# A change to a kernel

A Trainium2 kernel in Tile for eight cores. Each change is traced through the code before it is run; then its result is given, and at the end why.

## The reference

~~~python
import numpy as np
import jax
import jax.numpy as jnp
def _softmax(x, axis=-1):
    return jax.nn.softmax(x, axis=axis)
def _gelu(x):
    return jax.nn.gelu(x, approximate=True)
def _silu(x):
    return jax.nn.silu(x)
def _sigmoid(x):
    return jax.nn.sigmoid(x)
def _layernorm(x, axis=-1, eps=1e-05):
    m = jnp.mean(x, axis=axis, keepdims=True)
    v = jnp.var(x, axis=axis, keepdims=True)
    return (x - m) / jnp.sqrt(v + eps)
def _scatter_add(tgt, idx, src, axis=0):
    return tgt.at[idx].add(src)
def _segment_sum(src, seg, n):
    return jax.ops.segment_sum(src, seg, n)
kernel_name = 'mk_prb_d1_jaxref_r8_8ea115'
def setup_float32(seed: int=0):
    np.random.seed(seed)
    _w = jnp.asarray
    def _L0_attn_setup():
        import jax, jax.numpy as jnp
        import numpy as np
        N_EMBD = 128
        N_HEAD = 16
        HEAD_DIM = N_EMBD // N_HEAD
        LATENT_DIM = N_EMBD // 2
        B, T = (4, 256)
        key = jax.random.key(0)
        ks = jax.random.split(key, 5)
        def init(k, fan_in, fan_out):
            bound = 1.0 / np.sqrt(fan_in)
            return jax.random.uniform(k, (fan_in, fan_out), jnp.float32, -bound, bound)
        return {'x': jax.random.normal(ks[0], (B, T, N_EMBD), jnp.float32), 'Wc_down': init(ks[1], N_EMBD, LATENT_DIM), 'Wq_up': init(ks[2], LATENT_DIM, N_EMBD), 'Wkv_up': init(ks[3], LATENT_DIM, 2 * HEAD_DIM), 'Wc_proj': init(ks[4], N_EMBD, N_EMBD)}
    _L0_attn_in = _L0_attn_setup()
    def _L0_ffn_setup():
        import jax, jax.numpy as jnp
        import numpy as np
        B, S, D, F, E, NS, K = (2, 128, 128, 512, 8, 8, 2)
        FS = F // NS
        key = jax.random.key(0)
        ks = jax.random.split(key, 8)
        scale = 0.02
        return {'hidden_states': jax.random.normal(ks[0], (B, S, D), jnp.float32), 'gate_W': jax.random.normal(ks[1], (E, D), jnp.float32) * scale, 'w1_e': jax.random.normal(ks[2], (E, D, F), jnp.float32) * scale, 'w3_e': jax.random.normal(ks[3], (E, D, F), jnp.float32) * scale, 'w2_e': jax.random.normal(ks[4], (E, F, D), jnp.float32) * scale, 'w1_s': jax.random.normal(ks[5], (NS, D, FS), jnp.float32) * scale, 'w3_s': jax.random.normal(ks[6], (NS, D, FS), jnp.float32) * scale, 'w2_s': jax.random.normal(ks[7], (NS, FS, D), jnp.float32) * scale}
    _L0_ffn_in = _L0_ffn_setup()
    _d = {'L0_attn_x': _L0_attn_in['x'], 'L0_attn_Wc_down': _L0_attn_in['Wc_down'], 'L0_attn_Wq_up': _L0_attn_in['Wq_up'], 'L0_attn_Wkv_up': _L0_attn_in['Wkv_up'], 'L0_attn_Wc_proj': _L0_attn_in['Wc_proj'], 'L0_ffn_gate_W': _L0_ffn_in['gate_W'], 'L0_ffn_w1_e': _L0_ffn_in['w1_e'], 'L0_ffn_w3_e': _L0_ffn_in['w3_e'], 'L0_ffn_w2_e': _L0_ffn_in['w2_e'], 'L0_ffn_w1_s': _L0_ffn_in['w1_s'], 'L0_ffn_w3_s': _L0_ffn_in['w3_s'], 'L0_ffn_w2_s': _L0_ffn_in['w2_s']}
    _x0 = _d['L0_attn_x']
    _d['L0_attn_x'] = jax.random.normal(jax.random.fold_in(jax.random.key(0), 1), (8, 512, 128), dtype=_x0.dtype)
    del _x0
    return _d
def reference_float32(L0_attn_x, L0_attn_Wc_down, L0_attn_Wq_up, L0_attn_Wkv_up, L0_attn_Wc_proj, L0_ffn_gate_W, L0_ffn_w1_e, L0_ffn_w3_e, L0_ffn_w2_e, L0_ffn_w1_s, L0_ffn_w3_s, L0_ffn_w2_s):
    def _L0_attn_ref(x, Wc_down, Wq_up, Wkv_up, Wc_proj):
        import jax, jax.numpy as jnp
        import numpy as np
        N_EMBD = 128
        N_HEAD = 16
        HEAD_DIM = N_EMBD // N_HEAD
        LATENT_DIM = N_EMBD // 2
        B, T = (4, 256)
        Bsz, Tlen, C = x.shape
        latent = x @ Wc_down
        q = (latent @ Wq_up).reshape(Bsz, Tlen, N_HEAD, HEAD_DIM)
        kv = latent @ Wkv_up
        k, v = (kv[..., :HEAD_DIM], kv[..., HEAD_DIM:])
        scale = 1.0 / np.sqrt(HEAD_DIM)
        att = jnp.einsum('bthd,bsd->bhts', q, k) * scale
        causal = jnp.tril(jnp.ones((Tlen, Tlen), dtype=bool))
        att = jnp.where(causal[None, None], att, -jnp.inf)
        att = jax.nn.softmax(att, axis=-1)
        y = jnp.einsum('bhts,bsd->bthd', att, v).reshape(Bsz, Tlen, C)
        return y @ Wc_proj
    def _L0_ffn_ref(hidden_states, gate_W, w1_e, w3_e, w2_e, w1_s, w3_s, w2_s):
        import jax, jax.numpy as jnp
        import numpy as np
        B, S, D, F, E, NS, K = (2, 128, 128, 512, 8, 8, 2)
        FS = F // NS
        b, s, d = hidden_states.shape
        e = gate_W.shape[0]
        flat = hidden_states.reshape(-1, d)
        T = flat.shape[0]
        logits = (flat @ gate_W.T).astype(jnp.float32)
        probs = jax.nn.softmax(logits, axis=-1)
        top_v, top_i = jax.lax.top_k(probs, K)
        gates = jnp.zeros((T, e), probs.dtype).at[jnp.arange(T)[:, None], top_i].set(top_v)
        g = jax.nn.silu(jnp.einsum('td,edf->etf', flat, w1_e))
        u = jnp.einsum('td,edf->etf', flat, w3_e)
        out_e = jnp.einsum('etf,efd->etd', g * u, w2_e)
        routed = jnp.einsum('te,etd->td', gates, out_e).reshape(b, s, d)
        gs = jax.nn.silu(jnp.einsum('bsd,ndf->nbsf', hidden_states, w1_s))
        us = jnp.einsum('bsd,ndf->nbsf', hidden_states, w3_s)
        shared = jnp.einsum('nbsf,nfd->bsd', gs * us, w2_s) / w1_s.shape[0]
        alpha = 0.5
        return alpha * shared + (1.0 - alpha) * routed
    x = L0_attn_x
    xn = _layernorm(x, axis=-1)
    x = x + _L0_attn_ref(xn, L0_attn_Wc_down, L0_attn_Wq_up, L0_attn_Wkv_up, L0_attn_Wc_proj) + _L0_ffn_ref(xn, L0_ffn_gate_W, L0_ffn_w1_e, L0_ffn_w3_e, L0_ffn_w2_e, L0_ffn_w1_s, L0_ffn_w3_s, L0_ffn_w2_s)
    return x
_drawn_inputs = setup_float32
def setup_float32(seed=0):
    import zlib
    import numpy as np
    out = dict(_drawn_inputs(seed))
    spreads = {}
    factors = {'L0_attn_Wc_down': 2.803,
     'L0_attn_Wq_up': 8.0,
     'L0_attn_Wkv_up': 2.872,
     'L0_attn_Wc_proj': 2.883,
     'L0_ffn_gate_W': 8.0,
     'L0_ffn_w1_e': 8.0,
     'L0_ffn_w3_e': 8.0,
     'L0_ffn_w2_e': 8.0,
     'L0_ffn_w1_s': 8.0,
     'L0_ffn_w3_s': 8.0,
     'L0_ffn_w2_s': 8.0}
    for name, (base, spread) in spreads.items():
        noise = np.random.default_rng([zlib.crc32(name.encode()), seed]).standard_normal(out[name].shape)
        drawn = base * np.exp(spread * noise) if base else spread * noise
        out[name] = jnp.asarray(drawn.astype(out[name].dtype))
    for name, factor in factors.items():
        out[name] = (out[name] * factor).astype(out[name].dtype)
    return out
def setup_inputs():
    return {k: jnp.asarray(v).astype(jnp.bfloat16) for k, v in setup_float32(0).items()}
def reference(**inputs):
    out = reference_float32(**{k: v.astype(jnp.float32) for k, v in inputs.items()})
    return jax.tree.map(lambda v: v.astype(jnp.bfloat16), out)
~~~

## The kernel

This version passes the check below.

~~~python
import numpy as np
import ml_dtypes
import concourse.bass as bass
import concourse.tile as tile
from concourse import mybir
F32 = mybir.dt.float32
BF = mybir.dt.bfloat16
ALU = mybir.AluOpType
ACTF = mybir.ActivationFunctionType
AX = mybir.AxisListType
CAP = 64
NS = 32
SHIFT = 55.0
SCALE = float(1.0 / np.sqrt(8.0))
def input_shard_spec():
    return {"L0_attn_x": (("core_a", "core_b", "hbm"), None, None)}
def _consts():
    p = np.arange(128)
    c = {}
    c["ident"] = np.eye(128)
    c["kmask"] = (p[:, None] // 8 == np.arange(16)[None, :]).astype(np.float64)
    s = np.arange(NS)
    c["cmask"] = np.where(s[None, :] > p[:, None], -1e30, 0.0)
    c["tri"] = (p[:, None] < p[None, :]).astype(np.float64)
    c["iota"] = np.tile(np.arange(1, CAP + 1), (128, 1))
    c["kone"] = np.tile(((p % 32 == 16) | (p % 32 == 17)).astype(np.float64)[None, :], (128, 1))
    names = list(c)
    offs, o = {}, 0
    for n in names:
        offs[n] = (o, c[n].shape[1])
        o += c[n].shape[1]
    b = np.concatenate([c[n] for n in names], axis=1).astype(ml_dtypes.bfloat16)
    f = np.zeros((128, 2), np.float32)
    f[:, 0] = np.where((p % 32 >= 8) & (p % 32 < 16), -1.0, 0.0)
    f[:, 1] = 1e-5
    return b, f, offs
def kernel(tc, ins, outs):
    nc = tc.nc
    x = ins["L0_attn_x"]
    wd, wq, wkv, wp = (ins["L0_attn_" + n] for n in ("Wc_down", "Wq_up", "Wkv_up", "Wc_proj"))
    gw = ins["L0_ffn_gate_W"]
    w1, w3, w2 = (ins["L0_ffn_" + n] for n in ("w1_e", "w3_e", "w2_e"))
    w1s, w3s, w2s = (ins["L0_ffn_" + n] for n in ("w1_s", "w3_s", "w2_s"))
    out = outs[0]
    cb, cf, offs = _consts()
    cb_d = nc.inline_tensor(cb, name="cb")
    cf_d = nc.inline_tensor(cf, name="cf")
    from contextlib import ExitStack
    es = ExitStack()
    with es:
        cp = es.enter_context(tc.sbuf_pool(name="cp", bufs=1))
        wk = es.enter_context(tc.sbuf_pool(name="wk", bufs=2))
        pp = es.enter_context(tc.sbuf_pool(name="pp", bufs=3))
        ps = es.enter_context(tc.psum_pool(name="ps", bufs=4))
        def m(shape=(128, 512), dt=F32):
            return ps.tile(list(shape), dt, tag="m", name="m")
        def big(shape):
            return ps.tile(list(shape), F32, tag="s2", name="s2", bufs=2)
        x_sb = cp.tile([128, 4, 128], BF, name="x_sb")
        nc.sync.dma_start(out=x_sb[:], in_=x[0].rearrange("(p i) d -> p i d", i=4))
        cbs = cp.tile([128, cb.shape[1]], BF, name="cbs")
        nc.sync.dma_start(out=cbs[:], in_=cb_d[:, :])
        wd_sb = cp.tile([128, 64], BF, name="wd_sb")
        nc.sync.dma_start(out=wd_sb[:], in_=wd[:, :])
        C = {n: cbs[:, o:o + w] for n, (o, w) in offs.items()}
        cfs = cp.tile([128, 2], F32, name="cfs")
        nc.sync.dma_start(out=cfs[:], in_=cf_d[:, :])
        wqkv = cp.tile([64, 144], BF, name="wqkv")
        nc.scalar.dma_start(out=wqkv[:, 0:128], in_=wq[:, :])
        nc.scalar.dma_start(out=wqkv[:, 128:144], in_=wkv[:, :])
        gw_sb = cp.tile([8, 128], BF, name="gw_sb")
        w1s_sb = cp.tile([128, 8, 64], BF, name="w1s_sb")
        w3s_sb = cp.tile([128, 8, 64], BF, name="w3s_sb")
        nc.sync.dma_start(out=w1s_sb[:], in_=w1s.rearrange("n d f -> d n f"))
        nc.sync.dma_start(out=w3s_sb[:], in_=w3s.rearrange("n d f -> d n f"))
        nc.sync.dma_start(out=gw_sb[:], in_=gw[:, :])
        w2s_sb = cp.tile([128, 4, 128], BF, name="w2s_sb")
        nc.sync.dma_start(out=w2s_sb[:], in_=w2s.rearrange("n f d -> (n f) d").rearrange("(p o) d -> p o d", o=4))
        wp_sb = cp.tile([128, 128], BF, name="wp_sb")
        nc.sync.dma_start(out=wp_sb[:], in_=wp[:, :])
        w1_sb = cp.tile([128, 8, 512], BF, name="w1_sb")
        w3_sb = cp.tile([128, 8, 512], BF, name="w3_sb")
        w2_sb = cp.tile([128, 8, 4, 128], BF, name="w2_sb")
        for q in range(4):
            e0, e1 = 2 * q, 2 * q + 2
            nc.sync.dma_start(out=w1_sb[:, e0:e1, :], in_=w1[e0:e1].rearrange("e d f -> d e f"))
            nc.sync.dma_start(out=w3_sb[:, e0:e1, :], in_=w3[e0:e1].rearrange("e d f -> d e f"))
        for q in range(4):
            e0, e1 = 2 * q, 2 * q + 2
            nc.sync.dma_start(out=w2_sb[:, e0:e1, :, :], in_=w2[e0:e1].rearrange("e (p o) d -> p e o d", o=4))
        eps = cp.tile([128, 1], F32, name="eps")
        nc.gpsimd.memset(eps[:], 1e-5)
        scr = cp.tile([128, 2], F32, name="scr")
        nc.vector.memset(scr[:], 1.0)
        nc.scalar.activation(out=scr[:, 0:1], in_=scr[:, 1:2], func=ACTF.Sqrt)
        dummy = cp.tile([128, 512], BF, name="dummy")
        nc.vector.memset(dummy[:], 0.0)
        ones = cp.tile([128, 128], BF, name="ones")
        nc.gpsimd.memset(ones[:], 1.0)
        one = cp.tile([1, 512], BF, name="one")
        nc.vector.memset(one[:], 1.0)
        warm = m()
        for _ in range(9):
            nc.tensor.matmul(warm[:], lhsT=dummy[:, 0:128], rhs=dummy[:], start=True, stop=True)
        negm = cp.tile([128, 4, 16, 32], BF, name="negm")
        nc.gpsimd.memset(negm[:], 0.0)
        nc.gpsimd.memset(negm[:, :, :, 17], -184.0)
        wqst = cp.tile([128, 2, 4, 4, 32], BF, name="wqst")
        nc.vector.memset(wqst[:], 0.0)
        wkst = cp.tile([128, 2, 4, 32], BF, name="wkst")
        nc.vector.memset(wkst[:], 0.0)
        kpad = cp.tile([128, 4, 512], BF, name="kpad")
        nc.gpsimd.memset(kpad[:], 0.0)
        va = cp.tile([128, 4, 9], BF, name="va")
        nc.gpsimd.memset(va[:], 1.0)
        st = cp.tile([128, 4, 6], F32, name="st")
        mv = cp.tile([128, 4, 2], F32, name="mv")
        for i in range(4):
            nc.vector.bn_stats(out=st[:, i, :], in_=x_sb[:, i, :])
        for i in range(4):
            nc.vector.bn_aggr(out=mv[:, i, :], in_=st[:, i, :])
        rstd = cp.tile([128, 4], F32, name="rstd")
        std = cp.tile([128, 4], F32, name="std")
        nc.scalar.activation(out=std[:], in_=mv[:, :, 1], func=ACTF.Sqrt, bias=eps[:], scale=1.0)
        nc.vector.reciprocal(rstd[:], std[:])
        def warmup(n, w=512):
            for _ in range(n):
                nc.tensor.matmul(warm[:, 0:w], lhsT=dummy[:, 0:128], rhs=dummy[:, 0:w], start=True, stop=True)
        wdT_ps = m((64, 128), BF)
        nc.tensor.transpose(wdT_ps[:], wd_sb[:], C["ident"])
        wdT = cp.tile([64, 128], BF, name="wdT")
        nc.scalar.copy(wdT[:], wdT_ps[:])
        warmup(4, 256)
        xnb = cp.tile([128, 4, 128], BF, name="xnb")
        xh = cp.tile([128, 512], BF, name="xh")
        xhp = xh[:].rearrange("c (p i) -> c i p", i=4)
        xts = []
        for ii in range(2):
            xt_ps = m((128, 2, 128), BF)
            xts.append(xt_ps)
            for i in (2 * ii, 2 * ii + 1):
                nc.vector.tensor_scalar(xnb[:, i, :], x_sb[:, i, :], mv[:, i, 0:1], rstd[:, i:i + 1], op0=ALU.subtract, op1=ALU.mult)
                nc.tensor.transpose(xt_ps[:, i % 2, :], xnb[:, i, :], C["ident"])
        warmup(2, 256)
        wf_ps = m((128, 144))
        nc.tensor.matmul(wf_ps[:], lhsT=wdT[:], rhs=wqkv[:], start=True, stop=True)
        wf = cp.tile([128, 2, 144], BF, name="wf")
        nc.scalar.copy(wf[:, 0, :], wf_ps[:])
        wkrep = cp.tile([128, 16, 8], BF, name="wkrep")
        nc.scalar.copy(wkrep[:], wf[:, 0, None, 128:136].to_broadcast([128, 16, 8]))
        for ii in range(2):
            nc.scalar.copy(xhp[:, 2 * ii:2 * ii + 2, :], xts[ii][:])
        q_ps = m()
        nc.tensor.matmul(q_ps[:], lhsT=wf[:, 0, 0:128], rhs=xh[:], start=True, stop=True)
        kr_ps = m((128, NS))
        nc.tensor.matmul(kr_ps[:], lhsT=wkrep[:].rearrange("l h d -> l (h d)"), rhs=xh[:, 0:NS], start=True, stop=True)
        qt = cp.tile([128, 512], BF, name="qt")
        nc.scalar.copy(qt[:], q_ps[:])
        kbd = cp.tile([128, 16, NS], BF, name="kbd")
        nc.vector.tensor_tensor(kbd[:], C["kmask"][:, :, None].to_broadcast([128, 16, NS]),
                                kr_ps[:, None, :].to_broadcast([128, 16, NS]), op=ALU.mult)
        qa = cp.tile([128, 4, 512], BF, name="qa")
        kk = cp.tile([128, 512], BF, name="kk")
        nc.vector.tensor_tensor(wf[:, 1, :], wf_ps[:], wf[:, 0, :], op=ALU.subtract)
        for z in range(2):
            for r in range(2):
                nc.vector.tensor_copy(wkst[:, z, :, 8 * r:8 * r + 8], wf[:, z, None, 128:136].to_broadcast([128, 4, 8]))
                nc.gpsimd.tensor_copy(wqst[:, z, :, :, 8 * r:8 * r + 8], wf[:, z, 0:128].rearrange("l (g j d) -> l g j d", g=4, j=4))
        warmup(3)
        def sample(g):
            sm = m((128, 4, 4, NS))
            for i in range(4):
                nc.tensor.matmul(sm[:, i, :, :], lhsT=qt[:, i * 128:(i + 1) * 128], rhs=kbd[:, 4 * g:4 * g + 4, :], start=True, stop=(i > 0))
                if i == 0:
                    nc.tensor.matmul(sm[:, 0, :, :], lhsT=C["ident"], rhs=C["cmask"][:, None, :].to_broadcast([128, 4, NS]), start=False, stop=True)
            nc.vector.tensor_reduce(out=negm[:, :, 4 * g:4 * g + 4, 16], in_=sm[:], axis=AX.X, op=ALU.max, negate=True)
        def stack(g):
            qg = m()
            for z in range(2):
                nc.tensor.matmul(qg[:], lhsT=wqst[:, z, g, :, :].rearrange("l j c -> l (j c)"), rhs=xh[:], start=(z == 0), stop=False)
            for i in range(4):
                nc.tensor.matmul(qg[:, i * 128:(i + 1) * 128], lhsT=negm[:, i, 4 * g:4 * g + 4, :].rearrange("p j c -> p (j c)"),
                                 rhs=C["ident"], start=False, stop=(i == 3))
            nc.scalar.copy(qa[:, g, :], qg[:])
        sample(0)
        k_ps = big((128, 2, 512))[:, 0, :]
        for z in range(2):
            nc.tensor.matmul(k_ps, lhsT=wkst[:, z, :, :].rearrange("l j c -> l (j c)"), rhs=xh[:], start=(z == 0), stop=False)
        nc.tensor.matmul(k_ps, lhsT=C["kone"][0:1, :], rhs=one[:], start=False, stop=True)
        kh = cp.tile([128, 512], BF, name="kh")
        nc.scalar.copy(kh[:], k_ps)
        nc.scalar.activation(out=scr[:, 0:1], in_=kh[:, 0:1], func=ACTF.Exp)
        warmup(2)
        stack(0)
        nc.vector.scalar_tensor_tensor(kk[:], kh[:], cfs[:, 0:1], k_ps, op0=ALU.mult, op1=ALU.add)
        for j in range(4):
            r = slice(32 * j, 32 * j + 32)
            nc.vector.tensor_copy(kpad[r, j, :], kk[r, :])
        hs = cp.tile([128, 4, 512], BF, name="hs")
        w1f = w1s_sb[:].rearrange("d n f -> d (n f)").rearrange("d (p o) -> d p o", o=4)
        w3f = w3s_sb[:].rearrange("d n f -> d (n f)").rearrange("d (p o) -> d p o", o=4)
        def shared():
            for o in range(4):
                gp, up_ = m(), m()
                nc.tensor.matmul(gp[:], lhsT=w1f[:, :, o], rhs=xh[:], start=True, stop=True)
                nc.tensor.matmul(up_[:], lhsT=w3f[:, :, o], rhs=xh[:], start=True, stop=True)
                th = wk.tile([128, 512], BF, tag="sg", name="sg")
                nc.scalar.activation(out=th[:], in_=gp[:], func=ACTF.Tanh, scale=0.5)
                t = wk.tile([128, 512], BF, tag="st", name="st")
                nc.vector.scalar_tensor_tensor(t[:], th[:], 1.0, gp[:], op0=ALU.add, op1=ALU.mult)
                nc.vector.scalar_tensor_tensor(hs[:, o, :], t[:], 0.03125, up_[:], op0=ALU.mult, op1=ALU.mult)
                yield
        yt = cp.tile([128, 4, 128], BF, name="yt")
        rla = cp.tile([128, 4, 4, 4], F32, name="rla")
        probs = {}
        def scores(g):
            pa, pb = [], []
            probs[g] = (pa, pb, [])
            def score(dst, j, b, t0):
                n = dst.shape[-1]
                nc.tensor.matmul(dst, lhsT=kpad[:, j, b * 128:(b + 1) * 128], rhs=qa[:, g, t0:t0 + n], start=True, stop=True)
            for jp in range(2):
                for kind in range(2):
                    s2 = big((128, 2, 512))
                    for jj in range(2):
                        j = 2 * jp + jj
                        if kind == 0:
                            score(s2[:, jj, :], j, 0, 0)
                        else:
                            score(s2[:, jj, 0:384], j, 1, 128)
                            score(s2[:, jj, 384:512], j, 3, 384)
                    p = pp.tile([128, 2, 512], BF, tag="pa%d" % kind, name="p", bufs=4)
                    nc.scalar.activation(out=p[:], in_=s2[:], func=ACTF.Exp, scale=SCALE)
                    for a in ((0,) if kind == 0 else (0, 384)):
                        nc.gpsimd.affine_select(out=p[:, :, a:a + 128], in_=p[:, :, a:a + 128], compare_op=ALU.is_ge, fill=0.0, base=0,
                                                pattern=[[0, 2], [1, 128]], channel_multiplier=-1)
                    (pa if kind == 0 else pb).append(p)
                    yield
            s2 = big((128, 4, 256))
            for j in range(4):
                score(s2[:, j, :], j, 2, 256)
            pc = pp.tile([128, 4, 256], BF, tag="pc", name="pc", bufs=2)
            nc.scalar.activation(out=pc[:], in_=s2[:], func=ACTF.Exp, scale=SCALE)
            nc.gpsimd.affine_select(out=pc[:, :, 0:128], in_=pc[:, :, 0:128], compare_op=ALU.is_ge, fill=0.0, base=0,
                                    pattern=[[0, 4], [1, 128]], channel_multiplier=-1)
            probs[g][2].append(pc)
            yield
        def attend(g):
            pa, pb, pcs = probs.pop(g)
            y = m((128, 4, 4, 9))
            for j in range(4):
                A, B = pa[j // 2][:, j % 2, :], pb[j // 2][:, j % 2, :]
                for i in range(4):
                    for b in range(i + 1):
                        if b == 0:
                            w = A[:, i * 128:(i + 1) * 128]
                        elif b == 1:
                            w = B[:, (i - 1) * 128:i * 128]
                        elif b == 2:
                            w = pcs[0][:, j, (i - 2) * 128:(i - 1) * 128]
                        else:
                            w = B[:, 384:512]
                        nc.tensor.matmul(y[:, i, j, :], lhsT=w, rhs=va[:, b, :], start=(b == 0), stop=(b == i))
            rl = rla[:, g, :, :]
            nc.vector.reciprocal(rl, y[:, :, :, 8])
            nc.vector.tensor_tensor(yt[:, :, 32 * g:32 * g + 32].rearrange("p i (j d) -> p i j d", j=4), y[:, :, :, 0:8],
                                    rla[:, g, :, :, None].to_broadcast([128, 4, 4, 8]), op=ALU.mult)
        h = cp.tile([128, 8, 4, 4, CAP], BF, name="h")
        obs = cp.tile([128, 4, 4, 128], BF, name="obs")
        w1v = w1_sb[:].rearrange("d e (p o) -> d e p o", o=4)
        w3v = w3_sb[:].rearrange("d e (p o) -> d e p o", o=4)
        def up(q, silu):
            for e in (2 * q, 2 * q + 1):
                rhs = xg[:, e, :, :].rearrange("p i c -> p (i c)")
                for oo in range(2):
                    if silu and oo == 0:
                        gu = big((128, 2, 2, 256))
                        gu = (gu[:, 0, :, :], gu[:, 1, :, :])
                    else:
                        gu = (m((128, 2, 256))[:], m((128, 2, 256))[:])
                    for z in range(2):
                        nc.tensor.matmul(gu[0][:, z, :], lhsT=w1v[:, e, :, 2 * oo + z], rhs=rhs, start=True, stop=True)
                    for z in range(2):
                        nc.tensor.matmul(gu[1][:, z, :], lhsT=w3v[:, e, :, 2 * oo + z], rhs=rhs, start=True, stop=True)
                    sg = wk.tile([128, 2, 256], BF, tag="sg", name="sg")
                    hd = h[:, e, 2 * oo:2 * oo + 2, :, :].rearrange("p o i c -> p o (i c)")
                    if silu:
                        nc.scalar.activation(out=sg[:], in_=gu[0], func=ACTF.Silu)
                        nc.vector.scalar_tensor_tensor(hd, sg[:], 2.0, gu[1], op0=ALU.mult, op1=ALU.mult)
                    else:
                        nc.scalar.activation(out=sg[:], in_=gu[0], func=ACTF.Tanh, scale=0.5)
                        t = wk.tile([128, 2, 256], BF, tag="st", name="st")
                        nc.vector.scalar_tensor_tensor(t[:], sg[:], 1.0, gu[0], op0=ALU.add, op1=ALU.mult)
                        nc.vector.tensor_tensor(hd, t[:], gu[1], op=ALU.mult)
                    yield
        def down(q):
            o_ps = m((128, 4, 128))
            for i in range(4):
                for o in range(4):
                    for z in range(2):
                        e = 2 * q + z
                        nc.tensor.matmul(o_ps[64 * z:64 * z + 64, i, :], lhsT=h[:, e, o, i, :], rhs=w2_sb[:, e, o, :], start=(o == 0), stop=(o == 3))
            nc.vector.tensor_tensor(obs[:, q, :, :], o_ps[:], gsl[:, q, :, None].to_broadcast([128, 4, 128]), op=ALU.mult)
        def mix(a, b=None):
            a, b = a, b or iter(())
            more = True
            while more:
                more = False
                for it in (a, b):
                    if next(it, "end") != "end":
                        more = True
        gates = cp.tile([128, 4, 8], BF, name="gates")
        disp = cp.tile([128, 4, 8, CAP], BF, name="disp")
        xg = cp.tile([128, 8, 4, CAP], BF, name="xg")
        cmb = cp.tile([128, 4, 4, 128], BF, name="cmb")
        pos = cp.tile([128, 4, 8], BF, name="pos")
        def prep():
            xrT_ps = m((128, 512), BF)
            for i in range(4):
                nc.tensor.transpose(xrT_ps[:, i * 128:(i + 1) * 128], x_sb[:, i, :], C["ident"])
            xrT = cp.tile([128, 512], BF, name="xrT")
            nc.vector.tensor_copy(xrT[:], xrT_ps[:])
            gt_ps = m((128, 8), BF)
            nc.tensor.transpose(gt_ps[:], gw_sb[:], C["ident"][0:8, 0:8])
            gwt = cp.tile([128, 8], BF, name="gwt")
            nc.vector.tensor_copy(gwt[:], gt_ps[:])
            lg_ps = m((128, 5, 8))
            for i in range(4):
                nc.tensor.matmul(lg_ps[:, i, :], lhsT=xrT[:, i * 128:(i + 1) * 128], rhs=gwt[:], start=True, stop=True)
            nc.tensor.matmul(lg_ps[:, 4, :], lhsT=ones[:], rhs=gwt[:], start=True, stop=True)
            gs = cp.tile([128, 4, 8], F32, name="gs")
            nc.vector.tensor_tensor(gs[:], mv[:, :, 0:1].to_broadcast([128, 4, 8]), lg_ps[:, None, 4, :].to_broadcast([128, 4, 8]), op=ALU.mult)
            lg = cp.tile([128, 4, 8], F32, name="lg")
            nc.vector.tensor_tensor(lg[:], lg_ps[:, 0:4, :], gs[:], op=ALU.subtract)
            nc.vector.tensor_tensor(lg[:], lg[:], rstd[:, :, None].to_broadcast([128, 4, 8]), op=ALU.mult)
            top = cp.tile([128, 4, 8], F32, name="top")
            for i in range(4):
                nc.vector.max(out=top[:, i, :], in_=lg[:, i, :])
            sel = cp.tile([128, 4, 8], BF, name="sel")
            nc.vector.tensor_tensor(sel[:], lg[:], top[:, :, 1:2].to_broadcast([128, 4, 8]), op=ALU.is_ge)
            pos_ps = m((128, 4, 8))
            nc.tensor.matmul(pos_ps[:].rearrange("p i e -> p (i e)"), lhsT=C["tri"], rhs=sel[:].rearrange("p i e -> p (i e)"), start=True, stop=True)
            nc.vector.scalar_tensor_tensor(pos[:], pos_ps[:], 1.0, sel[:], op0=ALU.add, op1=ALU.mult)
            ex = cp.tile([128, 4, 8], F32, name="ex")
            nc.vector.tensor_tensor(ex[:], lg[:], top[:, :, 0:1].to_broadcast([128, 4, 8]), op=ALU.subtract)
            nc.scalar.activation(out=ex[:], in_=ex[:], func=ACTF.Exp)
            sume = cp.tile([128, 4], F32, name="sume")
            nc.vector.tensor_reduce(out=sume[:], in_=ex[:], axis=AX.X, op=ALU.add)
            nc.vector.reciprocal(sume[:], sume[:])
            nc.vector.scalar_tensor_tensor(ex[:], ex[:], 0.25, sel[:], op0=ALU.mult, op1=ALU.mult)
            nc.vector.tensor_tensor(gates[:], ex[:], sume[:, :, None].to_broadcast([128, 4, 8]), op=ALU.mult)
            sample(1)
            stack(1)
            yield
            sample(2)
            stack(2)
            yield
            sample(3)
            stack(3)
            yield
            v_ps = m((128, 4, 8))
            for i in range(4):
                for z in range(2):
                    nc.tensor.matmul(v_ps[:, i, :], lhsT=xh[:, i * 128:(i + 1) * 128], rhs=wf[:, z, 136:144], start=(z == 0), stop=(z == 1))
            nc.vector.tensor_copy(va[:, :, 0:8], v_ps[:])
            for i in range(4):
                yield
                nc.vector.tensor_tensor(disp[:, i, :, :], C["iota"][:, None, :].to_broadcast([128, 8, CAP]),
                                        pos[:, i, :, None].to_broadcast([128, 8, CAP]), op=ALU.is_equal)
                xg_ps = m()
                nc.tensor.matmul(xg_ps[:], lhsT=xnb[:, i, :], rhs=disp[:, i, :, :].rearrange("p e c -> p (e c)"), start=True, stop=True)
                (nc.vector.tensor_copy if i % 2 == 0 else nc.scalar.copy)(xg[:, :, i, :], xg_ps[:].rearrange("p (e c) -> p e c", e=8))
        gsl = cp.tile([128, 4, 4], F32, name="gsl")
        def slots():
            gs_ps = m((128, 4, 4, 2))
            for i in range(4):
                ct = m((128, 4, 128), BF)
                for q in range(4):
                    d = disp[:, i, 2 * q:2 * q + 2, :].rearrange("p e c -> p (e c)")
                    nc.tensor.transpose(ct[:, q, :], d, C["ident"])
                    nc.tensor.matmul(gs_ps[:, q, i, :], lhsT=d, rhs=gates[:, i, 2 * q:2 * q + 2], start=True, stop=True)
                nc.vector.tensor_copy(cmb[:, i, :, :], ct[:])
            for z in range(2):
                nc.vector.tensor_copy(gsl[64 * z:64 * z + 64, :, :], gs_ps[64 * z:64 * z + 64, :, :, z])
        s0, pr = scores(0), prep()
        for it in (s0, s0, pr, s0, s0, pr, s0, pr):
            next(it)
        mix(pr)
        mix(scores(1), up(0, False))
        attend(0)
        slots()
        down(0)
        mix(scores(2), up(1, False))
        attend(1)
        down(1)
        mix(scores(3), shared())
        attend(2)
        mix(up(2, True))
        attend(3)
        fl = cp.tile([128, 96], BF, name="fl")
        rlf = rla[:].rearrange("p g i j -> p (g i j)")
        nc.vector.tensor_scalar(fl[:, 64:96], pos[:].rearrange("p i e -> p (i e)"), CAP + 0.5, None, op0=ALU.is_gt)
        nc.vector.tensor_scalar(fl[:, 0:64], rlf, 1e33, None, op0=ALU.is_gt)
        nc.vector.scalar_tensor_tensor(fl[:, 0:64], rlf, 1e-33, fl[:, 0:64], op0=ALU.is_lt, op1=ALU.add)
        f_ps = m((1, 96))
        nc.tensor.matmul(f_ps[:], lhsT=ones[:, 0:1], rhs=fl[:], start=True, stop=True)
        flr = cp.tile([1, 1], F32, name="flr")
        nc.vector.tensor_reduce(out=flr[:], in_=f_ps[:], axis=AX.X, op=ALU.max)
        fli = cp.tile([1, 1], mybir.dt.int32, name="fli")
        nc.vector.tensor_copy(fli[:], flr[:])
        down(2)
        mix(up(3, True))
        yT_ps = m((128, 512), BF)
        for i in range(4):
            nc.tensor.transpose(yT_ps[:, i * 128:(i + 1) * 128], yt[:, i, :], C["ident"])
        yT = cp.tile([128, 512], BF, name="yT")
        nc.vector.tensor_copy(yT[:], yT_ps[:])
        yTv = yT[:].rearrange("c (p i) -> c p i", i=4)
        hsv = hs[:].rearrange("f o (p i) -> f o p i", i=4)
        fins = []
        for z in range(2):
            fin = m((128, 2, 128))
            fins.append(fin)
            for i in (2 * z, 2 * z + 1):
                f = fin[:, i % 2, :]
                nc.tensor.matmul(f, lhsT=C["ident"], rhs=x_sb[:, i, :], start=(i % 2 == 0), stop=False)
                for o in range(4):
                    nc.tensor.matmul(f, lhsT=hsv[:, o, :, i], rhs=w2s_sb[:, o, :], start=False, stop=False)
                nc.tensor.matmul(f, lhsT=yTv[:, :, i], rhs=wp_sb[:], start=False, stop=False)
                for q in range(3):
                    nc.tensor.matmul(f, lhsT=cmb[:, i, q, :], rhs=obs[:, q, i, :], start=False, stop=False)
        down(3)
        mine = [cp.tile([128, 2, 128], BF, name="mine%d" % z) for z in range(2)]
        every = [cp.tile([128, 8, 256], BF, name="every%d" % z) for z in range(2)]
        outv = out.rearrange("r (p i) d -> p r i d", i=4)
        for z in range(2):
            for i in (2 * z, 2 * z + 1):
                nc.tensor.matmul(fins[z][:, i % 2, :], lhsT=cmb[:, i, 3, :], rhs=obs[:, 3, i, :], start=False, stop=(i % 2 == 1))
            nc.scalar.copy(mine[z][:], fins[z][:])
        bad = nc.values_load(fli[0:1, 0:1], min_val=0, max_val=256)
        with tc.If(bad > 0, preferred_fallthrough_block=False):
            cm = cp.tile([128, 896], BF, name="cm")
            nc.gpsimd.memset(cm[:], 0.0)
            nc.gpsimd.affine_select(out=cm[:], in_=cm[:], compare_op=ALU.is_ge, fill=-1e30, base=384, pattern=[[-1, 896]], channel_multiplier=1)
            kt_ps = m((8, 512))
            for z in range(2):
                nc.tensor.matmul(kt_ps[:], lhsT=wf[:, z, 128:136], rhs=xh[:], start=(z == 0), stop=(z == 1))
            kt = cp.tile([8, 2, 512], BF, name="kt")
            nc.vector.tensor_copy(kt[:, 0, :], kt_ps[:])
            nc.vector.tensor_tensor(kt[:, 1, :], kt_ps[:], kt[:, 0, :], op=ALU.subtract)
            with tc.For_i(0, 16, 1) as hh:
                qh_ps = m((8, 512))
                for z in range(2):
                    nc.tensor.matmul(qh_ps[:], lhsT=wf[:, z, bass.ds(hh * 8, 8)], rhs=xh[:], start=(z == 0), stop=(z == 1))
                qh = wk.tile([8, 2, 512], BF, tag="qh", name="qh")
                nc.vector.tensor_copy(qh[:, 0, :], qh_ps[:])
                nc.vector.tensor_tensor(qh[:, 1, :], qh_ps[:], qh[:, 0, :], op=ALU.subtract)
                for i in range(4):
                    tok = slice(i * 128, (i + 1) * 128)
                    sc = m()
                    nc.tensor.matmul(sc[:], lhsT=qh[:, 0, tok], rhs=kt[:, 0, :], start=True, stop=False)
                    nc.tensor.matmul(sc[:], lhsT=qh[:, 0, tok], rhs=kt[:, 1, :], start=False, stop=False)
                    nc.tensor.matmul(sc[:], lhsT=qh[:, 1, tok], rhs=kt[:, 0, :], start=False, stop=False)
                    nc.tensor.matmul(sc[:], lhsT=C["ident"], rhs=cm[:, 384 - 128 * i:896 - 128 * i], start=False, stop=True)
                    mx = wk.tile([128, 2], F32, tag="mx", name="mx")
                    nc.vector.tensor_reduce(out=mx[:, 0:1], in_=sc[:], axis=AX.X, op=ALU.max)
                    nc.vector.tensor_scalar(mx[:, 1:2], mx[:, 0:1], -SCALE, None, op0=ALU.mult)
                    pr_ = wk.tile([128, 512], BF, tag="pr", name="pr")
                    nc.scalar.activation(out=pr_[:], in_=sc[:], func=ACTF.Exp, scale=SCALE, bias=mx[:, 1:2])
                    pt_ps = m((128, 512), BF)
                    for b in range(4):
                        nc.tensor.transpose(pt_ps[:, b * 128:(b + 1) * 128], pr_[:, b * 128:(b + 1) * 128], C["ident"])
                    pt = wk.tile([128, 512], BF, tag="pt", name="pt")
                    nc.vector.tensor_copy(pt[:], pt_ps[:])
                    ys = m((128, 9))
                    for b in range(4):
                        nc.tensor.matmul(ys[:], lhsT=pt[:, b * 128:(b + 1) * 128], rhs=va[:, b, :], start=(b == 0), stop=(b == 3))
                    nc.vector.reciprocal(mx[:, 0:1], ys[:, 8:9])
                    nc.vector.tensor_tensor(yt[:, i, bass.ds(hh * 8, 8)], ys[:, 0:8], mx[:, 0:1].to_broadcast([128, 8]), op=ALU.mult)
            rt = cp.tile([128, 4, 128], F32, name="rt")
            nc.vector.memset(rt[:], 0.0)
            with tc.For_i(0, 8, 1) as ee:
                hx = wk.tile([128, 4, 512], BF, tag="hx", name="hx", bufs=1)
                for o in range(4):
                    gx, ux = m(), m()
                    nc.tensor.matmul(gx[:], lhsT=w1v[:, bass.ds(ee, 1), :, o].rearrange("d x p -> d (x p)"), rhs=xh[:], start=True, stop=True)
                    nc.tensor.matmul(ux[:], lhsT=w3v[:, bass.ds(ee, 1), :, o].rearrange("d x p -> d (x p)"), rhs=xh[:], start=True, stop=True)
                    sx = wk.tile([128, 512], BF, tag="sg", name="sg")
                    nc.scalar.activation(out=sx[:], in_=gx[:], func=ACTF.Silu)
                    nc.vector.scalar_tensor_tensor(hx[:, o, :], sx[:], 2.0, ux[:], op0=ALU.mult, op1=ALU.mult)
                ox = m((128, 4, 128))
                hxv = hx[:].rearrange("f o (p i) -> f o p i", i=4)
                for i in range(4):
                    for o in range(4):
                        nc.tensor.matmul(ox[:, i, :], lhsT=hxv[:, o, :, i], rhs=w2_sb[:, bass.ds(ee, 1), o, :].rearrange("f x d -> f (x d)"), start=(o == 0), stop=(o == 3))
                tx = wk.tile([128, 4, 128], F32, tag="tx", name="tx", bufs=1)
                nc.vector.tensor_tensor(tx[:], ox[:], gates[:, :, bass.ds(ee, 1)].to_broadcast([128, 4, 128]), op=ALU.mult)
                nc.vector.tensor_tensor(rt[:], rt[:], tx[:], op=ALU.add)
            yx_ps = m((128, 512), BF)
            for i in range(4):
                nc.tensor.transpose(yx_ps[:, i * 128:(i + 1) * 128], yt[:, i, :], C["ident"])
            nc.vector.tensor_copy(yT[:], yx_ps[:])
            fx = m((128, 4, 128))
            for i in range(4):
                nc.tensor.matmul(fx[:, i, :], lhsT=C["ident"], rhs=x_sb[:, i, :], start=True, stop=False)
                for o in range(4):
                    nc.tensor.matmul(fx[:, i, :], lhsT=hsv[:, o, :, i], rhs=w2s_sb[:, o, :], start=False, stop=False)
                nc.tensor.matmul(fx[:, i, :], lhsT=yTv[:, :, i], rhs=wp_sb[:], start=False, stop=True)
            for z in range(2):
                nc.vector.tensor_tensor(mine[z][:], fx[:, 2 * z:2 * z + 2, :], rt[:, 2 * z:2 * z + 2, :], op=ALU.add)
        with tc.collective(replica_groups=[list(range(8))], shared_outs=[e[:] for e in every], sems=2) as cc:
            for z in range(2):
                cc.remote_dma_broadcast_einops(every[z][:], mine[z][:].rearrange("p i d -> p (i d)"), remote_sem=cc.sems[z], repeat="R p f -> S p R f")
            for z in range(2):
                cc.wait_inc(cc.sems[z], 16, acquire=[every[z][:]])
        for z in range(2):
            (nc.sync if z == 0 else nc.scalar).dma_start(out=outv[:, :, 2 * z:2 * z + 2, :], in_=every[z][:].rearrange("p r (i d) -> p r i d", i=2))
~~~

## The check

Each version is built for the chip and then run in the instruction-level simulator with its race detector on. The run must end, and the outputs must be finite and agree with the reference within bounds. A version can fail by a data race, a semaphore race, a deadlock, NaN or inf, wrong values, a read of memory that it has not written, or a refusal by the build. The simulator fills memory that was never written with NaN and refuses most reads of bytes that still belong to an earlier tile. Tile gives a tile its slot at its first write; tiles of one tag take their slots in the order in which the code first writes them, while other ready work may be reordered; a deadlock over slots is found when the kernel is built. The race detector takes semaphore waits and drains, with what follows from them, as order. Queue order serves between TensorE's matmuls and transposes, except in the row-tile case below; on another engine it does not order a compute instruction's write after an earlier compute instruction's read, whatever the distance. It also counts as data races, when nothing orders them, two engines on one PSUM bank and 32-partition quadrant, reads included; two matmuls from different row tiles of one tiling mode into one bank and quadrant; and two Pool instructions in which different Q7 cores both read or both write the same 16 partitions, the cores being counted from each operand's start partition. A wait on an engine's compute instruction covers its earlier compute instructions. Most reads of SBUF or PSUM bytes last written under another tensor's name are refused, padding included.

## Change 1, to the kernel above

~~~diff
--- before.py
+++ after.py
@@ -104,7 +104,7 @@
             nc.tensor.matmul(warm[:], lhsT=dummy[:, 0:128], rhs=dummy[:], start=True, stop=True)
         negm = cp.tile([128, 4, 16, 32], BF, name="negm")
         nc.gpsimd.memset(negm[:], 0.0)
-        nc.gpsimd.memset(negm[:, :, :, 17], -184.0)
+        nc.gpsimd.memset(negm[:, :, :, 17], -198.0)
         wqst = cp.tile([128, 2, 4, 4, 32], BF, name="wqst")
         nc.vector.memset(wqst[:], 0.0)
         wkst = cp.tile([128, 2, 4, 32], BF, name="wkst")
@@ -400,8 +400,8 @@
         fl = cp.tile([128, 96], BF, name="fl")
         rlf = rla[:].rearrange("p g i j -> p (g i j)")
         nc.vector.tensor_scalar(fl[:, 64:96], pos[:].rearrange("p i e -> p (i e)"), CAP + 0.5, None, op0=ALU.is_gt)
-        nc.vector.tensor_scalar(fl[:, 0:64], rlf, 1e33, None, op0=ALU.is_gt)
-        nc.vector.scalar_tensor_tensor(fl[:, 0:64], rlf, 1e-33, fl[:, 0:64], op0=ALU.is_lt, op1=ALU.add)
+        nc.vector.tensor_scalar(fl[:, 0:64], rlf, 1e34, None, op0=ALU.is_gt)
+        nc.vector.scalar_tensor_tensor(fl[:, 0:64], rlf, 1e-36, fl[:, 0:64], op0=ALU.is_lt, op1=ALU.add)
         f_ps = m((1, 96))
         nc.tensor.matmul(f_ps[:], lhsT=ones[:, 0:1], rhs=fl[:], start=True, stop=True)
         flr = cp.tile([1, 1], F32, name="flr")
~~~

### Trace

1. Hunk by hunk.
- Hunk 1: the second memset of `negm`, column 17 of each 32-wide group, goes from -184.0 to -198.0. The tile stays `[128, 4, 16, 32]` BF, same engine, same bytes.
- Hunk 2: two immediates on `fl[:, 0:64]`: the `is_gt` bound goes from 1e33 to 1e34, and the `is_lt` bound from 1e-33 to 1e-36. No tag, bank, shape, index or semaphore changes.

2. How does -198 reach the scores? `stack(g)` transposes `negm` through `C["ident"]` into `qg`, and `nc.scalar.copy(qa[:, g, :], qg[:])` rounds to bf16. 198 is 11000110 in binary, eight significant bits, so it is exact in bf16. The rows of `wqst` from 16 up are zero, so row 17 of each head group holds -198 alone. On the key side `C["kone"]` puts 1 at rows 16 and 17; `cfs[:, 0:1]` is 0 there, so `kk` keeps 1. The score is therefore q·k minus the sampled maximum minus 198.

3. In nats, with `SCALE` = 0.35355: 184 was 65.05 and 198 is 70.0. If the sampled maximum is the true maximum, the largest `p` is e^-70, about 4e-31. The smallest normal bf16 is about 1.2e-38, e^-87.3. Is the tail lost? Weights below e^-17.3 of the top one, about 3e-8, may vanish; 512 of them come to about 2e-5, far below bf16 rounding.

4. Low end of the flag: does the normal case cross 1e34? `rla` is 1/l, and l at least about e^-70 gives at most 2.5e30. 1e34 is e^78.3, leaving 8.3 nats for the sampled maximum to exceed the exact one. Before, 1e33 (e^76) against 65.05 left about 10.9. The sample uses `wf[:, 0, ...]`, bf16 `qt` and bf16 `kbd`, then a bf16 `negm`.
   Scores have a spread near 57 before scaling: latent std about 1.6, q about 7.5, k about 2.7, eight terms. A maximum near 600 rounds in `negm` by at most 2, or 0.7 nat; rounding of q and k adds of the order of a nat. That stays inside 8.3. At the edge itself, e^-78.3 with 9 nats to underflow, dropped terms are each below about 1.2e-4 of l, so an unflagged row there is still usable.

5. Block 0 with causal masking: could the sample contain a later key? `cmask` adds -1e30 where s > p for i = 0, so token 0 samples key 0 only. For i = 1, 2, 3 all 32 sampled keys are earlier. The sampled maximum is always an allowed key, so l is bounded below as in step 4.

6. High end: can l up to 1e36 overflow without a flag? 1e36 is e^82.9, so the allowed excess over the sample is about 153 nats, formerly about 141. `p` in bf16 reaches about 3.4e38. `y` sums p times v, with v of std about 2.7, so about 1e37 in fp32: finite. `reciprocal` returns 1e-36, above the normal limit 1.18e-38, and y times that is ordinary. The ScalarE computes in fp32, by the Trainium skill's activation page. Finite on this side as well.

7. Real overflow and zero, by the arithmetic of the bounds alone: l = inf gives 1/l = 0, less than 1e-36, and l = 0 gives inf, greater than 1e34, both on the flagged side. Any given score now passes through a smaller exponential, so infinities before `affine_select` become rarer. Both immediates are normal fp32 numbers, which the skill gives as the VectorE's immediate type.

8. The flag route: `fl` holds 0 or 1; `ones` sums at most 128, inside `max_val=256`. A row may change sides. A row newly flagged takes the exact recomputation in `tc.If`; a row no longer flagged has finite, accurate sums by steps 4 and 6. Either answer is within reach of the reference.

9. Ordering: the two memsets of `negm` run on the same engine over overlapping bytes, and Tile's write-after-write tracking adds the dependency; the `fl` reads and writes keep their extents. No instruction is added or removed, so waits and slots keep their form.

10. Weighing: the riskiest new access is the narrower low margin against `1e34`. It closes on the estimated error of about two nats against 8.3, and a miss would go to the fallback. No race, slot or legality question is opened. The forecast is a pass.

Verdict before the run: it passes the check (chance of passing: 94 in 100).

### Result

The version passed the check.

## Why change 1 passed

A near version produced NaN or inf:

~~~text
concourse.bass_interp.WorkerFailure: Worker process crashed during simulation: 1 (exit code 1), 2 (exit code 1), 3 (exit code 1), 4 (exit code 1), 5 (exit code 1), 6 (exit code 1), 7 (exit code 1), 8 (exit code 1)
Worker 1 raised bass_rust.NonfiniteError: dt.float32@s2_280_set:[[1024, 128], [1, 1024]]_acted has 30400 nonfinite elements, 23.193359375%
(The other workers' errors are in this exception's `raised`, and on stderr.)
~~~

From that version to this one:

~~~diff
--- before.py
+++ after.py
@@ -105,5 +105,5 @@
         negm = cp.tile([128, 4, 16, 32], BF, name="negm")
         nc.gpsimd.memset(negm[:], 0.0)
-        nc.gpsimd.memset(negm[:, :, :, 17], 300.0)
+        nc.gpsimd.memset(negm[:, :, :, 17], -198.0)
         wqst = cp.tile([128, 2, 4, 4, 32], BF, name="wqst")
         nc.vector.memset(wqst[:], 0.0)
@@ -401,6 +401,6 @@
         rlf = rla[:].rearrange("p g i j -> p (g i j)")
         nc.vector.tensor_scalar(fl[:, 64:96], pos[:].rearrange("p i e -> p (i e)"), CAP + 0.5, None, op0=ALU.is_gt)
-        nc.vector.tensor_scalar(fl[:, 0:64], rlf, 1e33, None, op0=ALU.is_gt)
-        nc.vector.scalar_tensor_tensor(fl[:, 0:64], rlf, 1e-33, fl[:, 0:64], op0=ALU.is_lt, op1=ALU.add)
+        nc.vector.tensor_scalar(fl[:, 0:64], rlf, 1e34, None, op0=ALU.is_gt)
+        nc.vector.scalar_tensor_tensor(fl[:, 0:64], rlf, 1e-36, fl[:, 0:64], op0=ALU.is_lt, op1=ALU.add)
         f_ps = m((1, 96))
         nc.tensor.matmul(f_ps[:], lhsT=ones[:, 0:1], rhs=fl[:], start=True, stop=True)
~~~

The tight place is `nc.scalar.activation(out=p[:], in_=s2[:], func=ACTF.Exp, scale=SCALE)`. It runs before `affine_select`, so later keys are exponentiated too, and the sampled maximum does not bound them.

What keeps it finite is `nc.gpsimd.memset(negm[:, :, :, 17], -198.0)`. Through `C["kone"]` that value is added to every score. Times `SCALE` (0.35355) it is -70.0 nats. fp32 overflows near e^88.7, so a score must exceed the sampled maximum by about 158.7 nats before Exp gives inf. With -184.0 that was about 153.8, so on this side the change only widens the room.

The near version holds 300.0, which is +106.1 nats. Any score higher than 17.3 nats below the sampled maximum then overflows, the maximum itself included. Its message names an `s2` tile after the activation, with 30400 nonfinite elements of 128 × 1024 = 131072, the stated 23.19 percent. The message numbers the tile 280; which score tile of the code that is, it does not say.

At the low end the top weight is about e^-70, still 17.3 nats above the smallest normal value. The rule comes from the code's arithmetic and fp32's range. That a nonfinite activation result ends the run comes from the message.

On a chip. No chip run of this version is shown, and a pass in the simulator leaves that open.

The trace in hindsight. Steps 2 and 3 decided it: -198 is exact in bf16, reaches every score, and becomes -70.0 nats, with the top weight near 4e-31. Step 7 adds the point that matters before masking: each exponential is smaller than with -184.

One limit on step 7: its route "l = inf gives 1/l = 0" does not help in this check once Exp itself gives inf, because the near run stopped at the activation. The trace put no figure on the masked keys; the comparison with -184 covers them.

Step 4's "of the order of a nat" is an estimate. Its "still usable" at the edge is not shown either: 512 dropped terms of 1.2e-4 could come to about 6 percent of l, and it is the margin of 8.3 nats that keeps rows away from there. The pass settles that the outputs agree, not whether the fallback ran.

To carry over. When the constant shift in an exponential is changed, convert it to nats with the scale and check both ends of fp32, counting the scores that are masked only after the exponential.
